# A change to a kernel

A Trainium2 kernel in raw Bass. Each change is traced through the code before it is run; then its result is given, and at the end why.

## The inputs

From the reference program:

~~~python
kernel_name = 'mk_macaron_d1_jaxref_r4_e3b5d6'
~~~

The reference program's inputs, by name, type and shape:

~~~text
L0_attn_x: float32 [2, 1024, 512]
L0_attn_Wq: float32 [512, 512]
L0_attn_Wk: float32 [512, 512]
L0_attn_Wv: float32 [512, 256]
L0_attn_Wgk1: float32 [512, 16]
L0_attn_Wgk2: float32 [16, 512]
L0_attn_bgk2: float32 [512]
L0_attn_Wg: float32 [512, 256]
L0_attn_Wnorm: float32 [64]
L0_attn_Wo: float32 [256, 512]
L0_ffn_gate_w: float32 [64, 512]
L0_ffn_mask_up_w: float32 [8, 512, 8]
L0_ffn_gate_proj_w: float32 [8, 352, 512]
L0_ffn_up_proj_w: float32 [8, 352, 512]
L0_ffn_down_proj_w: float32 [8, 512, 352]
L0_ffn_inv_map: int32 [8, 8]
~~~

## The kernel

This version passes the check below. Parts that the changes do not touch are left out, as marked.

~~~python
from contextlib import ExitStack
import numpy as np
import concourse.bass as bass
from concourse import mybir
ALU = mybir.AluOpType
ACT = mybir.ActivationFunctionType
AX = mybir.AxisListType
F32 = mybir.dt.float32
F32R = mybir.dt.float32r
I32 = mybir.dt.int32
P = 128
TOK = 2048
D = 512
KC = D // P
NB = 512
BLOCKS = TOK // NB
NT = NB // P
E = 64
HE = E // 2
G = 8
GS = E // G
I = 352
HALF = G * I // 2 // P
CH = 2 * HALF
TOPK = 8
H = 4
DV = 64
LOW = 16
CK = 64
NCK = NB // CK
EPS = 1e-5
SCALE = float(P) ** -0.5
NORM = 1.0 / 16.0
GW = 2 * P * KC
W_LO, W_M, WW = GW, 2 * GW, 2 * GW + 2 * P
SLABS = 7
S_V, S_G, S_QK, S_WO = 0, 1, 2, 6
PHASES = 8
BLK = (0, 1, 2, 0, 3, 1, 2, 3)
FINAL = (False, False, False, True, False, True, True, True)
ATT = {1: 0, 2: 1, 4: 2, 5: 3}
LN_R = (0, 1, 3, 5, 6, 8, 10, 11)
LN_T = (2, 4, 7, 9)
SLOTS = 3 * CH
def phase_a(b):
    return BLK.index(b)
def att_phase(t):
    return (1, 2, 4, 5)[t]
def build(nc, x, wgu, wdn, wat, w_gate, w_mup, w_gk1, w_gk2, bgk, wnorm, inv, c_id, c_mask, c_reset, c_iota, out):
    with ExitStack() as ctx:
        def sb(name, shape, dt=F32):
            return ctx.enter_context(nc.sbuf_tensor(name, shape, dt))
        def sem(name):
            return ctx.enter_context(nc.semaphore(name))
        scr_w = nc.dram_tensor("scr_w", (CH, P, WW), F32, kind="Internal").ap()
        scr_d = nc.dram_tensor("scr_d", (CH, P, 2 * D), F32, kind="Internal").ap()
        scr_s = nc.dram_tensor("scr_s", (2, G, NB), F32, kind="Internal").ap()
        scr_t = nc.dram_tensor("scr_t", (SLABS, P, 2 * GW), F32, kind="Internal").ap()
# ... lines 59 to 62 left out
        x_hi = sb("x_hi", [P, 2, KC, NB], F32R)
        x_lo = sb("x_lo", [P, 2, KC, NB], F32R)
# ... lines 65 to 72 left out
        gate_s = sb("gate_s", [P, KC, 2 * E], F32R)
        k1_s = sb("k1_s", [P, KC, P], F32R)
        gk2_s = sb("gk2_s", [P, D], F32R)
        zs = sb("zs", [P, NB], F32R)
        og = sb("og", [P, 2, 2, 2, P], F32R)
        bias = sb("bias", [P, H])
        wn = sb("wn", [P, DV])
        ident = sb("ident", [P, P])
        reset = sb("reset", [P, NB])
        perm = sb("perm", [E, E])
        perm_i = sb("perm_i", [E, E], I32)
        perm_w = sb("perm_w", [E, E])
        iota = sb("iota", [E, 1])
        stats = sb("stats", [P, NT, 6])
        mv = sb("mv", [P, NT, 2])
# ... lines 88 to 118 left out
        raw_k2 = k2t[:].rearrange("p a b -> p (a b)")
        xn = o_all[:].rearrange("p (a b) c -> p a (b c)", a=2)
        tb_flat = tb[:].rearrange("p a b -> p (a b)")
        r_a, r_b, r_c = (tb_flat[:, i * NT * E:(i + 1) * NT * E].rearrange("p (t e) -> p t e", t=NT) for i in range(3))
        route = tb_flat[:, 3 * NT * E:3 * NT * E + NT * 2 * P].rearrange("p (t c) -> p t c", t=NT)
        w_eT = tb_flat[0:E, 3 * NT * E + NT * 2 * P:3 * NT * E + NT * 2 * P + NB]
        e_pos, e_neg, e_rest = tb[:, 0:2, :], tb[:, 2:4, :], tb[:, 4:6, :]
        zmin, spl = tb[:, 0:4, :], b_all
        bank = [ctx.enter_context(nc.psum_tensor(f"bank{i}", [P, NB], F32)) for i in range(8)]
        YB, GB, UB, W0, W1 = bank[0:4], bank[4], bank[5], bank[6], bank[7]
        ld_id, ld_gate, ld_mup, ld_perm, ld_const, ld_mask = (
            sem(n) for n in ("ld_id", "ld_gate", "ld_mup", "ld_perm", "ld_const", "ld_mask"))
        ld_x = [sem(f"ld_x{i}") for i in range(5)]
        ld_x0 = [sem(f"ld_x0_{i}") for i in range(NT)]
        gate_hi_ok, gate_ok, decay_hi, decay_ok = (sem(n) for n in ("gate_hi_ok", "gate_ok", "decay_hi", "decay_ok"))
        raw_gu_in = [sem(f"raw_gu_in{i}") for i in range(2)]
        raw_d_in = [sem(f"raw_d_in{i}") for i in range(2)]
        raw_t_in = sem("raw_t_in")
        w_in = [sem(f"w_in{i}") for i in range(2)]
        d_in = [sem(f"d_in{i}") for i in range(2)]
        t_in = [sem(f"t_in{i}") for i in range(2)]
        st_w = [sem(f"st_w{i}") for i in range(2)]
# ... lines 141 to 147 left out
        pool_init, setup_hi, setup_lo, perm_ok = (sem(n) for n in ("pool_init", "setup_hi", "setup_lo", "perm_ok"))
        zero_ok = sem("zero_ok")
        g_ok, u_ok, d_used, sig_ok, t1_ok, t2_ok, a_hi_ok, a_lo_ok, x_ok = (
            sem(n) for n in ("g_ok", "u_ok", "d_used", "sig_ok", "t1_ok", "t2_ok", "a_hi_ok", "a_lo_ok", "x_ok"))
        stats_ok, mv_ok, ve_ok, rstd_ok, xn_ok, xT_ok, x_hi_ok, x_lo_ok = (
            sem(n) for n in ("stats_ok", "mv_ok", "ve_ok", "rstd_ok", "xn_ok", "xT_ok", "x_hi_ok", "x_lo_ok"))
        logit_ok, logit_cp, rmax_ok, exp_ok, top_ok, wT_ok, wT_cp, flat_ok, gmax_ok, gexp_ok, route_ok, routeT_ok, route_cp = (
            sem(n) for n in ("logit_ok", "logit_cp", "rmax_ok", "exp_ok", "top_ok", "wT_ok", "wT_cp", "flat_ok", "gmax_ok",
                             "gexp_ok", "route_ok", "routeT_ok", "route_cp"))
        dve_step = sem("dve_step")
        v_mm, g_mm, vt_ok, gt_ok, gtw_ok, z1_ok, zs_hi_ok, zs_ok, z_mm, zmin_ok, zabs_ok, zexp_ok, zln_ok = (
            sem(n) for n in ("v_mm", "g_mm", "vt_ok", "gt_ok", "gtw_ok", "z1_ok", "zs_hi_ok", "zs_ok", "z_mm", "zmin_ok",
                             "zabs_ok", "zexp_ok", "zln_ok"))
        scan_ok, rest_ok, e_ok, q_mm, k_mm, q_cp, k_cp, qe_ok, kd_ok, k2_ok = (
            sem(n) for n in ("scan_ok", "rest_ok", "e_ok", "q_mm", "k_mm", "q_cp", "k_cp", "qe_ok", "kd_ok", "k2_ok"))
        k2T_ok, k2_cp, sc_ok, sc_cp, sc_mask, upd_ok, state_ok, o_ok, o_cp, ms_ok, rr_ok, og_ok = (
            sem(n) for n in ("k2T_ok", "k2_cp", "sc_ok", "sc_cp", "sc_mask", "upd_ok", "state_ok", "o_ok", "o_cp", "ms_ok",
                             "rr_ok", "og_ok"))
        ogT_ok, og_hi_ok, og_lo_ok, wo_ok, x2_ok = (sem(n) for n in ("ogT_ok", "og_hi_ok", "og_lo_ok", "wo_ok", "x2_ok"))
        x_t = x.rearrange("(b t p) d -> b p t d", p=P, t=NT)
        out_t = out.rearrange("(b t p) d -> b p t d", p=P, t=NT)
        N_CONST = 10
        def wait(eng, s, v):
            if v > 0:
                eng.wait_ge(s, v)
        def cols(i, n=P):
            return slice(i * n, (i + 1) * n)
        def xr(b):
            return x_res[:, b % 3, :, :]
        def tr_bank(p, i):
            return YB[i] if p == 0 else W1
        def router_src(p):
            return q_all[:] if p == phase_a(3) else xr(BLK[p])
        def group_rows(c):
            j, half = c // 2, c % 2
            ends = [r for r in range(32, P, 32) if (j * P + r) % I == 0]
            return [(half * (G // 2) + (j * P + r0) // I, r0, r1) for r0, r1 in zip([0] + ends, ends + [P])]
        def s_fill(n):
            return 16 * sum(len(group_rows(i % CH)) for i in range(n % 2, n + 1, 2))
        def slab_at(t, s):
            n = t * SLABS + s
            return n % 2, n // 2 + 1
        block = ctx.enter_context(nc.Block())
        @block.sync
        def _(sp):
            def raw(c):
# ... lines 194 to 198 left out
            def raw_slab(s):
                wait(sp, t_lo_ok, s)
                sp.dma_start(raw_t, wat[s]).then_inc(raw_t_in, 16)
# ... lines 202 to 207 left out
            def load_d(p, c):
                n, half = p * CH + c, c % 2
                if p == 1 and c < 2:
                    sp.wait_ge(st_d[half], 16 * HALF)
                sp.wait_ge(d_used, n - 1)
                sp.dma_start(dt[:, half, :].bitcast(F32), scr_d[c]).then_inc(d_in[half], 16)
            for i in range(NT):
# ... lines 215 to 258 left out
            def store_d(c):
                pool.wait_ge(d_lo_ok, c + 1)
                pool.dma_start(scr_d[c], dt[:, c % 2, :].bitcast(F32)).then_inc(st_d[c % 2], 16)
            def store_t(s):
                pool.wait_ge(t_lo_ok, s + 1)
                pool.dma_start(scr_t[s], tw[:, s % 2, :].bitcast(F32)).then_inc(st_t[s % 2], 16)
            def load_t(t, s):
                slot, fill = slab_at(t, s)
                pool.dma_start(tw[:, slot, :].bitcast(F32), scr_t[s]).then_inc(t_in[slot], 16)
# ... lines 268 to 300 left out
            def rms(t, h):
                pool.wait_ge(ms_ok, t * H + h + 1)
                nc.gpsimd.tensor_tensor(rr[:], ms[:], mhalf[:], ALU.pow).then_inc(rr_ok, 1)
            def store_out(p):
                for i in range(NT):
                    pool.wait_ge(x_ok, p * NT + i + 1)
                    pool.dma_start(out_t[BLK[p]][:, i, :], xr(BLK[p])[:, i, :]).then_inc(st_out[i], 16)
# ... lines 308 to 333 left out
        def _(act):
            def copy(dst, src):
                return nc.scalar.activation(dst, src, ACT.Copy)
            def gu_hi(c):
                half = c % 2
                act.wait_ge(raw_gu_in[half], 16 * (c // 2 + 1))
                wait(act, u_ok, c - 1)
                wait(act, st_w[half], 16 * (c // 2))
                copy(wt[:, half, 0:GW], raw_gu[:, half, :]).then_inc(gu_hi_ok, 1)
            def d_hi(c):
                half = c % 2
                act.wait_ge(raw_d_in[half], 16 * (c // 2 + 1))
                wait(act, d_used, c - 1)
                wait(act, st_d[half], 16 * (c // 2))
                copy(dt[:, half, 0:D], raw_d[:, half, :]).then_inc(d_hi_ok, 1)
            def t_hi(s):
                act.wait_ge(raw_t_in, 16 * (s + 1))
                wait(act, st_t[s % 2], 16 * (s // 2))
                copy(tw[:, s % 2, 0:GW], raw_t).then_inc(t_hi_ok, 1)
            def m_top(c):
                act.wait_ge(m_raw_ok, c + 1)
                wait(act, u_ok, c - 1)
                wait(act, st_w[c % 2], 16 * (c // 2))
                copy(wt[:, c % 2, W_M:WW], m_raw).then_inc(m_top_ok, 1)
            def hi(r, i, s, b):
                act.wait_ge(xT_ok, r * NT + i + 1)
                copy(x_hi[:, s, :, cols(i)], b[:].rearrange("p (k c) -> p k c", k=KC)).then_inc(x_hi_ok, 1)
            def router(p, k):
                r = LN_R[p]
                if k in (32, 33, 35, 36):
                    i = (32, 33, 35, 36).index(k)
                    if i == 0 and p:
                        wait(act, u_ok, (p - 1) * CH)
                        if p - 1 in ATT:
                            act.wait_ge(k_mm, (ATT[p - 1] + 1) * H)
                    hi(r, i, p % 2, tr_bank(p, i))
                elif k == 38:
                    act.wait_ge(logit_ok, p + 1)
                    if p - 1 in ATT:
                        act.wait_ge(k2_ok, 2 * ATT[p - 1] + 2)
                    copy(r_a, W1[:].rearrange("p (t c) -> p t c", t=NT)[:, :, 0:E]).then_inc(logit_cp, 1)
                elif k == 39:
                    act.wait_ge(rmax_ok, p + 1)
                    nc.scalar.activation(r_b, r_b, ACT.Exp).then_inc(exp_ok, 1)
                elif k == 43:
                    act.wait_ge(wT_ok, p + 1)
                    copy(w_eT, W1[0:E, :]).then_inc(wT_cp, 1)
                elif k == 45:
                    act.wait_ge(gmax_ok, p + 1)
                    nc.scalar.activation(r_b, r_b, ACT.Exp).then_inc(gexp_ok, 1)
                elif k in (49, 50, 51):
                    i = k - 49
                    act.wait_ge(routeT_ok, p * 3 + i + 1)
                    if i == 0:
                        wait(act, u_ok, (p - 1) * CH)
                    b = YB[i + 1] if p == 0 else W1
                    if i < 2:
                        copy(softT[:, p % 2, i, :], b[:]).then_inc(route_cp, 1)
                    else:
                        wait(act, st_s, 16 * p)
                        copy(scal_row[:], b[0:G, :]).then_inc(route_cp, 1)
                        act.wait_ge(route_cp, 3 * (p + 1))
                        act.dma_start(scr_s[p % 2], scal_row[:]).then_inc(st_s, 16)
            def exps(t, pair):
                hs = slice(2 * pair, 2 * pair + 2)
                act.wait_ge(scan_ok, t * H + 2 * pair + 2)
                act.wait_ge(rest_ok, 2 * t + pair + 1)
                act.wait_ge(scan_ok, (t + 1) * H)
                wait(act, k2_ok, 2 * t + pair)
                nc.scalar.activation(e_pos, b_all[:, hs, :], ACT.Exp, scale=NORM).then_inc(e_ok, 1)
                nc.scalar.activation(e_neg, b_all[:, hs, :], ACT.Exp, scale=-NORM).then_inc(e_ok, 1)
                nc.scalar.activation(e_rest, e_rest, ACT.Exp, scale=NORM).then_inc(e_ok, 1)
            def attention(t, k, q):
# ... lines 407 to 412 left out
                elif k == 14:
                    act.wait_ge(z1_ok, t + 1)
                    wait(act, z_mm, t * H)
                    copy(zs[:], W1[:]).then_inc(zs_hi_ok, 1)
                elif k in (16, 17, 18, 19):
                    h = k - 16
                    act.wait_ge(z_mm, t * H + h + 1)
                    act.wait_ge(zmin_ok, t * H + h + 1)
                    if h == 0:
                        wait(act, sc_ok, t * H)
                    nc.scalar.activation(spl[:, h, :], (W1, W0)[h % 2][:], ACT.Abs, bias=bias[:, h:h + 1]).then_inc(zabs_ok, 1)
                    if h == H - 1:
                        act.wait_ge(zabs_ok, (t + 1) * H)
# ... lines 426 to 435 left out
                elif 22 <= k <= 29:
                    h = (k - 22) // 2
                    if k % 2 == 0:
                        act.wait_ge(q_mm, t * H + h + 1)
                        wait(act, o_ok, t * H)
                        copy(q_all[:, h, :], W1[:]).then_inc(q_cp, 1)
                    else:
                        act.wait_ge(k_mm, t * H + h + 1)
                        wait(act, k2T_ok, t * H)
                        copy(k_all[:, h, :], W0[:]).then_inc(k_cp, 1)
                    if k in (25, 29):
                        exps(t, k // 28)
                if k >= 30 and (k - 30) // 6 < H:
                    h = (k - 30) // 6
                    if (k - 30) % 6 == 0:
                        act.wait_ge(k2T_ok, t * H + h + 1)
                        wait(act, upd_ok, t * H + h)
                        copy(k2t[:], W0[:].rearrange("p (t c) -> p t c", t=NT)).then_inc(k2_cp, 1)
                    elif (k - 30) % 6 == 1:
                        act.wait_ge(sc_ok, t * H + h + 1)
                        wait(act, o_ok, t * H + h - 1)
                        if t == 0 and h == 0:
                            act.wait_ge(zero_ok, 3)
                        b = W0[:].rearrange("p (t c) -> p t c", t=NT)
                        copy(scm[0:CK, h % 2, :, 0:CK], b[0:CK, :, 0:CK])
                        copy(scm[CK:P, h % 2, :, CK:P], b[CK:P, :, CK:P]).then_inc(sc_cp, 1)
                if k in (40, 46, 52, 58):
                    h = (k - 40) // 6
# ... lines 464 to 467 left out
                    copy(o_all[0:CK, :, cols(h, DV)], b[0:CK, :, 0:DV])
                    copy(o_all[CK:P, :, cols(h, DV)], b[CK:P, :, DV:2 * DV]).then_inc(o_cp, 1)
                elif k in (61, 62, 63, 64):
                    i = k - 61
                    act.wait_ge(ogT_ok, t * NT + i + 1)
                    wait(act, wo_ok, t * NT + i - 1)
                    copy(og[:, i % 2, 0, :, :], W1[:, 0:2 * P].rearrange("p (v c) -> p v c", v=2)).then_inc(og_hi_ok, 1)
            def pieces(n):
                q, k = n // SLOTS, n % SLOTS
                if q in ATT:
                    attention(ATT[q], k, q)
                if q + 1 < PHASES:
                    router(q + 1, k)
            def load_s(n):
                p, c = n // CH, n % CH
                if c < 2:
                    act.wait_ge(st_s, 16 * (p + 1))
                for g, r0, r1 in group_rows(c):
                    act.dma_start(s_bc[r0:r1, n % 2, :], scr_s[p % 2, g, :].partition_broadcast(r1 - r0)).then_inc(s_in[n % 2], 16)
            def silu(n):
                act.wait_ge(g_ok, n + 1)
                wait(act, t1_ok, n)
                nc.scalar.activation(sig[:], GB[:], ACT.Silu).then_inc(sig_ok, 1)
            def round_a(n):
                act.wait_ge(t2_ok, n + 1)
                wait(act, d_used, n - 1)
                copy(a_hi[:, n % 2, :], act_t[:]).then_inc(a_hi_ok, 1)
            def decay_weights():
                act.wait_ge(ld_const, 16 * N_CONST)
                act.wait_ge(zero_ok, 1)
                k1v = k1_s[:].rearrange("p k (r a e) -> p k r a e", r=4, a=2)
                copy(k1v[:, :, :, 0, :], raw_k1.unsqueeze(2).broadcast_to([P, KC, 4, LOW]))
                copy(gk2_s[:], raw_k2).then_inc(decay_hi, 1)
            act.dma_start(ident[:], c_id).then_inc(ld_id, 16)
            act.dma_start(raw_gate, w_gate).then_inc(ld_gate, 16)
            act.dma_start(raw_mup.rearrange("p k h e -> p k (h e)"), w_mup).then_inc(ld_mup, 16)
# ... lines 504 to 507 left out
            act.wait_ge(ld_gate, 16)
            copy(gate_s[:, :, 0:E], raw_gate).then_inc(gate_hi_ok, 1)
            router(0, 35)
            router(0, 36)
# ... lines 512 to 524 left out
                router(0, k)
            m_top(0)
            for k in range(43, SLOTS):
                router(0, k)
            load_s(0)
            load_s(1)
            d_hi(0)
            for p in range(PHASES):
                for c in range(CH):
                    n = p * CH + c
                    silu(n)
                    pieces(3 * n)
                    pieces(3 * n + 1)
                    round_a(n)
                    if n + 2 < PHASES * CH:
                        load_s(n + 2)
                    if n == 1:
                        decay_weights()
                    pieces(3 * n + 2)
                    if p == 0:
                        if c + 2 < CH:
                            gu_hi(c + 2)
                        if c + 1 < CH:
                            m_top(c + 1)
                            d_hi(c + 1)
                        if c % 2 == 0 and c // 2 - 1 in range(SLABS):
                            t_hi(c // 2 - 1)
        @block.vector
        def _(dve):
            def tt(dst, a, b, op):
                return nc.vector.tensor_tensor(dst, a, b, op)
            steps = [0]
            def step(ins):
                steps[0] += 1
                ins.then_inc(dve_step, 1)
                dve.wait_ge(dve_step, steps[0])
            def bcast(ap, n):
                return ap.unsqueeze(len(ap.shape)).broadcast_to(list(ap.shape) + [n])
            def gu_lo(c):
                half = c % 2
                dve.wait_ge(gu_hi_ok, c + 1)
                tt(wt[:, half, W_LO:W_M], raw_gu[:, half, :], wt[:, half, 0:GW].bitcast(F32), ALU.subtract).then_inc(gu_lo_ok, 1)
            def d_lo(c):
                half = c % 2
                dve.wait_ge(d_hi_ok, c + 1)
                tt(dt[:, half, D:2 * D], raw_d[:, half, :], dt[:, half, 0:D].bitcast(F32), ALU.subtract).then_inc(d_lo_ok, 1)
            def t_lo(s):
                dve.wait_ge(t_hi_ok, s + 1)
                tt(tw[:, s % 2, GW:2 * GW], raw_t, tw[:, s % 2, 0:GW].bitcast(F32), ALU.subtract).then_inc(t_lo_ok, 1)
            def m_mask(c):
                dve.wait_ge(m_mm, c + 1)
                wait(dve, m_ok, c)
                if c == 0:
                    dve.wait_ge(ld_mask, 16)
                tt(m_raw.rearrange("p (a c) -> p a c", a=2), W0[:, 0:2 * P].rearrange("p (a c) -> p a c", a=2),
                   mask[:, c // 2, :].unsqueeze(1).broadcast_to([P, 2, P]), ALU.mult).then_inc(m_raw_ok, 1)
            def m_rest(c):
                half = c % 2
                dve.wait_ge(m_top_ok, c + 1)
                rows = slice(E, E + HE)
                tt(wt[rows, half, W_M:WW], m_raw[rows, :], wt[rows, half, W_M:WW].bitcast(F32),
                   ALU.subtract).then_inc(m_ok, 1)
            def stats_of(r, i, src):
                nc.vector.bn_stats(stats[:, i, :], src[:, i, :]).then_inc(stats_ok, 1)
                dve.wait_ge(stats_ok, r * NT + i + 1)
                nc.vector.bn_aggr(mv[:, i, :], stats[:, i, :]).then_inc(mv_ok, 1)
            def norm(r, i, src):
                dve.wait_ge(mv_ok, r * NT + i + 1)
                dve.wait_ge(rstd_ok, r * NT + i + 1)
                wait(dve, xT_ok, r * NT + i - 1)
                nc.vector.tensor_scalar(xn[:, i % 2, :], src[:, i, :], mv[:, i, 0:1], rstd[:, i:i + 1],
                                        ALU.subtract, ALU.mult).then_inc(xn_ok, 1)
            def low(r, i, s, b):
                dve.wait_ge(x_hi_ok, r * NT + i + 1)
                tt(x_lo[:, s, :, cols(i)], b[:].rearrange("p (k c) -> p k c", k=KC),
                   x_hi[:, s, :, cols(i)].bitcast(F32), ALU.subtract).then_inc(x_lo_ok, 1)
            def router(p, k):
                r, src = LN_R[p], router_src(p)
                r_g = [v.rearrange("p t (g s) -> p (t g) s", g=G) for v in (r_a, r_b, r_c)]
                mx, sm = r_m[:, 0:NT], r_s[:, 0:NT]
                if k == 28:
                    if not FINAL[p]:
                        dve.wait_ge(ld_x[BLK[p]], 16)
                    else:
                        dve.wait_ge(x2_ok, (BLK[p] + 1) * NT)
                    for i in range(NT):
                        stats_of(r, i, src)
                elif k == 31:
                    norm(r, 0, src)
                    norm(r, 1, src)
                elif k in (32, 33, 35, 36):
                    i = (32, 33, 35, 36).index(k)
                    low(r, i, p % 2, tr_bank(p, i))
                    if i < 2:
                        norm(r, i + 2, src)
                elif k == 38:
                    dve.wait_ge(logit_cp, p + 1)
                    step(tt(r_a, W1[:].rearrange("p (t c) -> p t c", t=NT)[:, :, E:2 * E], r_a, ALU.add))
                    step(nc.vector.tensor_reduce(mx, r_a, AX.X, ALU.max))
                    tt(r_b, r_a, bcast(mx, E), ALU.subtract).then_inc(rmax_ok, 1)
                elif k == 41:
                    dve.wait_ge(exp_ok, p + 1)
                    step(nc.vector.tensor_reduce(sm, r_b, AX.X, ALU.add))
                    step(nc.vector.reciprocal(sm, sm))
                    step(tt(r_a, r_b, bcast(sm, E), ALU.mult))
                    for i in range(NT):
                        ins = nc.vector.max(top[:, i, :], r_a[:, i, :])
                    step(ins)
                    for i in range(NT):
                        ins = nc.vector.match_replace(r_b[:, i, :], top[:, i, :], r_a[:, i, :], 0.0)
                    step(ins)
                    tt(r_c, r_a, r_b, ALU.subtract).then_inc(top_ok, 1)
                elif k == 44:
                    dve.wait_ge(flat_ok, p + 1)
                    step(nc.vector.tensor_copy(r_c, W1[:, 0:NT * E].rearrange("p (t e) -> p t e", t=NT)))
                    step(nc.vector.tensor_scalar(r_a, r_c, 0.0, -1e9, ALU.is_equal, ALU.mult))
                    step(tt(r_a, r_a, r_c, ALU.add))
                    step(nc.vector.tensor_reduce(r_m[:], r_g[0], AX.X, ALU.max))
                    tt(r_g[1], r_g[0], bcast(r_m[:], GS), ALU.subtract).then_inc(gmax_ok, 1)
                elif k == 46:
                    dve.wait_ge(gexp_ok, p + 1)
                    step(nc.vector.tensor_reduce(r_s[:], r_g[1], AX.X, ALU.add))
                    step(nc.vector.reciprocal(r_s[:], r_s[:]))
                    step(tt(r_g[0], r_g[1], bcast(r_s[:], GS), ALU.mult))
                    soft = r_a.rearrange("p t (h e) -> p t h e", h=2)
                    rs = route[:, :, 0:2 * P].rearrange("p t (h c) -> p t h c", h=2)
                    step(nc.vector.tensor_copy(rs[:, :, :, 0:HE].bitcast(F32R), soft))
                    tt(rs[:, :, :, HE:2 * HE], soft, rs[:, :, :, 0:HE], ALU.subtract)
                    nc.vector.tensor_copy(rs[:, :, :, 2 * HE:3 * HE], rs[:, :, :, 0:HE])
                    nc.vector.tensor_copy(rs[:, :, :, 3 * HE:4 * HE], rs[:, :, :, 0:HE])
                    nc.vector.tensor_reduce(scal[:].rearrange("p t g -> p (t g)"), r_g[2], AX.X, ALU.add).then_inc(route_ok, 1)
            def products(t, pair):
                hs = slice(2 * pair, 2 * pair + 2)
                dve.wait_ge(e_ok, 6 * t + 3 * pair + 3)
                dve.wait_ge(q_cp, t * H + 2 * pair + 2)
                dve.wait_ge(k_cp, t * H + 2 * pair + 2)
                nc.vector.tensor_copy(dec[:, hs, :], e_pos.rearrange("p h (c s) -> p h c s", s=CK)[:, :, :, CK - 1])
                nc.vector.scalar_tensor_tensor(q_all[:, hs, :], q_all[:, hs, :], SCALE, e_pos, ALU.mult, ALU.mult).then_inc(qe_ok, 1)
                tt(b_all[:, hs, :], k_all[:, hs, :], e_neg, ALU.mult).then_inc(kd_ok, 1)
                tt(k_all[:, hs, :], k_all[:, hs, :], e_rest, ALU.mult).then_inc(k2_ok, 1)
            def rest(t, pair):
                hs = slice(2 * pair, 2 * pair + 2)
                dve.wait_ge(scan_ok, t * H + 2 * pair + 2)
                b4 = b_all[:, hs, :].rearrange("p h (c s) -> p (h c) s", s=CK)
                tt(e_rest.rearrange("p h (c s) -> p (h c) s", s=CK), b4[:, :, CK - 1:CK].broadcast_to([P, 2 * NCK, CK]), b4,
                   ALU.subtract).then_inc(rest_ok, 1)
            def state_of(t, h):
                u = W0[:].rearrange("p (c v) -> p c v", v=DV)
                wait(dve, o_ok, t * H + h - 1)
                if t % 2 == 0:
                    step(nc.vector.memset(state[:, h % 2, 0, :], 0.0))
                else:
                    step(nc.vector.tensor_copy(state[:, h % 2, 0, :], carry[:, h, :]))
                dve.wait_ge(upd_ok, t * H + h + 1)
                for c in range(NCK):
                    new = state[:, h % 2, c + 1, :] if c + 1 < NCK else carry[:, h, :]
                    ins = nc.vector.scalar_tensor_tensor(new, state[:, h % 2, c, :], dec[:, h, c:c + 1], u[:, c, :], ALU.mult, ALU.add)
                    if c + 1 < NCK:
                        step(ins)
                    else:
                        ins.then_inc(state_ok, 1)
            def mean_square(t, h):
                o_h = o_all[:, :, cols(h, DV)]
                dve.wait_ge(o_cp, t * H + h + 1)
                wait(dve, og_ok, t * H + h)
                step(tt(sq[:], o_h, o_h, ALU.mult))
                step(nc.vector.tensor_reduce(ms[:], sq[:], AX.X, ALU.add))
                nc.vector.tensor_scalar(ms[:], ms[:], 1.0 / DV, EPS, ALU.mult, ALU.add).then_inc(ms_ok, 1)
# ... lines 693 to 699 left out
            def attention(t, k, q):
# ... lines 701 to 724 left out
                elif k == 14:
                    dve.wait_ge(zs_hi_ok, t + 1)
                    tt(zs[2 * LOW:4 * LOW, :], W1[2 * LOW:4 * LOW, :], zs[2 * LOW:4 * LOW, :].bitcast(F32),
                       ALU.subtract).then_inc(zs_ok, 1)
                elif k in (16, 17, 18, 19):
                    h = k - 16
                    dve.wait_ge(z_mm, t * H + h + 1)
                    if h == 0:
                        dve.wait_ge(routeT_ok, 3 * (q + 1))
                    nc.vector.tensor_scalar(zmin[:, h, :], (W1, W0)[h % 2][:], bias[:, h:h + 1], 0.0, ALU.add,
                                            ALU.min).then_inc(zmin_ok, 1)
# ... lines 736 to 739 left out
                elif k in (22, 23):
                    for h in (2 * k - 44, 2 * k - 43):
                        nc.vector.tensor_tensor_scan(b_all[:, h, :], reset[:], zmin[:, h, :], 0.0, ALU.mult, ALU.add).then_inc(scan_ok, 1)
                elif k == 24:
                    rest(t, 0)
                elif k == 26:
                    products(t, 0)
                    dve.wait_ge(k2_ok, 2 * t + 1)
                    rest(t, 1)
                elif k == 30:
                    products(t, 1)
                if k in (32, 38, 44, 50):
                    state_of(t, (k - 32) // 6)
                if k in (40, 46, 52, 58):
                    mean_square(t, (k - 40) // 6)
                if k in (42, 48, 54, 60):
                    gated(t, (k - 42) // 6)
                if k in (61, 62, 63, 64):
                    i = k - 61
                    dve.wait_ge(og_hi_ok, t * NT + i + 1)
                    tt(og[:, i % 2, 1, :, :], W1[:, 0:2 * P].rearrange("p (v c) -> p v c", v=2),
                       og[:, i % 2, 0, :, :].bitcast(F32), ALU.subtract).then_inc(og_lo_ok, 1)
                if k in (62, 63, 64, 65):
                    i = k - 62
                    dve.wait_ge(wo_ok, t * NT + i + 1)
                    tt(xb[:, i, :], W0[:], xb[:, i, :], ALU.add).then_inc(x2_ok, 1)
            def flush(p):
                xb = xr(BLK[p])
                dve.wait_ge(d_used, (p + 1) * CH)
                if p == phase_a(3):
                    dve.wait_ge(ld_x[4], 16)
                elif FINAL[p]:
                    dve.wait_ge(x2_ok, (BLK[p] + 1) * NT)
                elif p:
                    dve.wait_ge(ld_x[BLK[p]], 16)
                for i in range(NT):
                    nc.vector.scalar_tensor_tensor(xb[:, i, :], YB[i][:], 0.5, xb[:, i, :], ALU.mult, ALU.add).then_inc(x_ok, 1)
            def pieces(n):
                q, k = n // SLOTS, n % SLOTS
                if q == PHASES:
                    return
                if k == 2 and q:
                    flush(q - 1)
                if q in ATT:
                    attention(ATT[q], k, q)
                if q + 1 < PHASES:
                    router(q + 1, k)
            def gate(n):
                dve.wait_ge(u_ok, n + 1)
                wait(dve, a_lo_ok, n)
                dve.wait_ge(sig_ok, n + 1)
                tt(act_t[:], UB[:], sig[:], ALU.mult).then_inc(t1_ok, 1)
                dve.wait_ge(t1_ok, n + 1)
                dve.wait_ge(s_in[n % 2], s_fill(n))
                tt(act_t[:], s_bc[:, n % 2, :], act_t[:], ALU.mult).then_inc(t2_ok, 1)
            def rest_a(n):
                dve.wait_ge(t2_ok, n + 1)
                dve.wait_ge(a_hi_ok, n + 1)
                tt(a_lo[:, n % 2, :], act_t[:], a_hi[:, n % 2, :].bitcast(F32), ALU.subtract).then_inc(a_lo_ok, 1)
            def decay_rests():
                dve.wait_ge(decay_hi, 1)
                k1v = k1_s[:].rearrange("p k (r a e) -> p k r a e", r=4, a=2)
                tt(k1v[:, :, :, 1, :], raw_k1.unsqueeze(2).broadcast_to([P, KC, 4, LOW]), k1v[:, :, :, 0, :].bitcast(F32), ALU.subtract)
                rows = slice(4 * LOW, 6 * LOW)
                tt(gk2_s[rows, :], raw_k2[rows, :], gk2_s[rows, :].bitcast(F32), ALU.subtract).then_inc(decay_ok, 1)
            def first_stats(i):
                dve.wait_ge(ld_x0[i], 16)
                stats_of(LN_R[0], i, xr(0))
# ... lines 808 to 813 left out
            for i in range(NT):
# ... lines 815 to 817 left out
                if i == 2:
                    dve.wait_ge(gate_hi_ok, 1)
                    tt(gate_s[:, :, E:2 * E], raw_gate, gate_s[:, :, 0:E].bitcast(F32), ALU.subtract).then_inc(gate_ok, 1)
            dve.wait_ge(setup_hi, 2)
            for half in range(2):
                mp = mup[:, half, :, :].rearrange("p k (r e) -> p k r e", r=4)
                tt(mp[:, :, 3, :], raw_mup[:, :, half, :], mp[:, :, 0, :].bitcast(F32), ALU.subtract).then_inc(setup_lo, 1)
            gu_lo(0)
            gu_lo(1)
            dve.wait_ge(ld_perm, 32)
            nc.vector.tensor_copy(perm_w[:], perm_i[:]).then_inc(perm_ok, 1)
            dve.wait_ge(perm_ok, 1)
            nc.vector.tensor_scalar(perm[:], perm_w[:], 0.0, float(E), ALU.is_lt, ALU.mult).then_inc(perm_ok, 1)
            dve.wait_ge(perm_ok, 2)
            tt(perm[:], perm[:], perm_w[:], ALU.add).then_inc(perm_ok, 1)
            dve.wait_ge(perm_ok, 3)
            nc.vector.tensor_scalar(perm[:], perm[:], iota[:, 0:1], None, ALU.is_equal).then_inc(perm_ok, 1)
            for k in range(37, 43):
                router(0, k)
            m_mask(0)
            router(0, 43)
            router(0, 44)
            m_rest(0)
            for k in range(45, SLOTS):
                router(0, k)
            d_lo(0)
            for p in range(PHASES):
                for c in range(CH):
                    n = p * CH + c
                    gate(n)
                    pieces(3 * n + 1)
                    rest_a(n)
                    if n == 1:
                        decay_rests()
                    pieces(3 * n + 2)
                    if p == 0:
                        if c + 1 < CH:
                            m_mask(c + 1)
                            m_rest(c + 1)
                        if c + 2 < CH:
                            gu_lo(c + 2)
                        if c + 1 < CH:
                            d_lo(c + 1)
                        if c % 2 == 0 and c // 2 - 1 in range(SLABS):
                            t_lo(c // 2 - 1)
                    pieces(3 * n + 3)
            flush(PHASES - 1)
        @block.tensor
        def _(pe):
            mm = nc.tensor.matmul
            def three(dst, w, xs, start, stop):
                (wh, wl), (xh, xl) = w, xs
                mm(dst, wh, xh, start=start, stop=False)
                mm(dst, wl, xh, start=False, stop=False)
                return mm(dst, wh, xl, start=False, stop=stop)
            def xk(s, k, c=slice(0, NB)):
                return x_hi[:, s, k, c], x_lo[:, s, k, c]
            def turn(r, i, b):
                pe.wait_ge(xn_ok, r * NT + i + 1)
                for k in range(KC):
                    ins = nc.tensor.transpose(b[:, cols(k)], xn[:, i % 2, cols(k)], ident[:])
                ins.then_inc(xT_ok, 1)
            def router(p, k):
                r, s = LN_R[p], p % 2
                if k in (32, 33, 35, 36):
                    i = (32, 33, 35, 36).index(k)
                    if i == 0 and p:
                        pe.wait_ge(route_cp, 3 * p)
                        done = sum(q < p - 1 for q in ATT)
                        wait(pe, og_lo_ok, done * NT)
                        if p - 1 in ATT:
                            pe.wait_ge(q_cp, (ATT[p - 1] + 1) * H)
                    elif p:
                        pe.wait_ge(x_lo_ok, r * NT + i)
                    turn(r, i, tr_bank(p, i))
                elif k == 38:
                    pe.wait_ge(x_lo_ok, (r + 1) * NT)
                    for i in range(NT):
                        for kk in range(KC):
                            mm(W1[:, cols(i)], x_hi[:, s, kk, cols(i)], gate_s[:, kk, :], start=(kk == 0), stop=False)
                            ins = mm(W1[:, cols(i)], x_lo[:, s, kk, cols(i)], gate_s[:, kk, :], start=False, stop=(kk == KC - 1))
                    ins.then_inc(logit_ok, 1)
                elif k == 43:
                    pe.wait_ge(top_ok, p + 1)
                    for i in range(NT):
                        ins = nc.tensor.transpose(W1[0:E, cols(i)], r_c[:, i, :], ident[:])
                    ins.then_inc(wT_ok, 1)
                elif k == 44:
                    pe.wait_ge(wT_cp, p + 1)
                    for i in range(NT):
                        ins = mm(W1[:, cols(i, E)], w_eT[:, cols(i)], perm[:], start=True, stop=True)
                    ins.then_inc(flat_ok, 1)
                elif k in (49, 50, 51):
                    i = k - 49
                    pe.wait_ge(route_ok, p + 1)
                    if p:
                        if i == 0:
                            pe.wait_ge(gmax_ok, p + 1)
                        else:
                            pe.wait_ge(route_cp, 3 * p + i)
                    b = YB[i + 1] if p == 0 else W1
                    for j in range(NT):
                        if i < 2:
                            ins = nc.tensor.transpose(b[:, cols(j)], route[:, j, cols(i)], ident[:])
                        else:
                            ins = nc.tensor.transpose(b[0:G, cols(j)], scal[:, j, :], ident[:])
                    ins.then_inc(routeT_ok, 1)
            def attention(t, k, q):
                r, s = LN_T[t], (q + 1) % 2
# ... lines 927 to 965 left out
                elif k in (16, 17, 18, 19):
# ... lines 967 to 971 left out
                    else:
                        pe.wait_ge(zabs_ok, t * H + h - 1)
                    mm((W1, W0)[h % 2][:], gk2_s[:, cols(h)], zs[:], start=True, stop=True).then_inc(z_mm, 1)
                elif k in (20, 21):
                    n = k - 20
# ... lines 977 to 990 left out
                    hi, lo = slab(S_QK + h)
                    for kk in range(KC):
                        c = cols(is_k)
                        ins = three(b[:], (hi[:, kk, c], lo[:, kk, c]), xk(s, kk), kk == 0, kk == KC - 1)
                    ins.then_inc(done, 1)
                if k >= 30 and (k - 30) // 6 < H:
                    h, m = (k - 30) // 6, (k - 30) % 6
                    if m == 0:
                        pe.wait_ge(k2_ok, 2 * t + h // 2 + 1)
                        if h == 0:
                            pe.wait_ge(k_cp, (t + 1) * H)
                        elif h == 1:
                            pe.wait_ge(state_ok, t * H + 1)
# ... lines 1004 to 1053 left out
            def pieces(n):
                q, k = n // SLOTS, n % SLOTS
                if q in ATT:
                    attention(ATT[q], k, q)
                if q + 1 < PHASES:
                    router(q + 1, k)
            def weights(c):
                w = wt[:, c % 2, :]
                hi, lo = (w[:, i * GW:(i + 1) * GW].rearrange("p (k c) -> p k c", k=KC) for i in range(2))
                return hi, lo, w[:, W_M:WW]
            def masked(c):
                pe.wait_ge(gu_lo_ok, c + 1)
                wait(pe, m_raw_ok, c)
                hi, lo, _ = weights(c)
                for k in range(KC):
                    mm(W0[:, 0:2 * P], mup[:, c % 2, k, :], hi[:, k, :], start=(k == 0), stop=False)
                    ins = mm(W0[:, 0:2 * P], mup[:, c % 2, k, :], lo[:, k, :], start=False, stop=(k == KC - 1))
                ins.then_inc(m_mm, 1)
            def main(b, c0, p, c):
                hi, lo, _ = weights(c)
                for k in range(KC):
                    three(b[:], (hi[:, k, c0:c0 + P], lo[:, k, c0:c0 + P]), xk(p % 2, k), k == 0, False)
# ... lines 1076 to 1085 left out
            def down(n):
# ... lines 1087 to 1091 left out
                if c == 0 and p:
                    pe.wait_ge(x_ok, p * NT)
                pe.wait_ge(a_lo_ok, n + 1)
                w = dt[:, c % 2, :]
                for i in range(NT):
                    ins = three(YB[i][:], (a_hi[:, n % 2, cols(i)], a_lo[:, n % 2, cols(i)]), (w[:, 0:D], w[:, D:2 * D]), c == 0, c == CH - 1)
                ins.then_inc(d_used, 1)
            pe.wait_ge(ld_id, 16)
            for k in range(32, 37):
                router(0, k)
            pe.wait_ge(gate_ok, 1)
            router(0, 38)
            pe.wait_ge(setup_lo, 2)
            masked(0)
            main(GB, 0, 0, 0)
            main(UB, P, 0, 0)
            pe.wait_ge(perm_ok, 4)
            for k in range(43, SLOTS):
                router(0, k)
            for p in range(PHASES):
                if p == 0:
                    pe.wait_ge(x_lo_ok, NT)
                else:
                    pe.wait_ge(x_lo_ok, (LN_R[p] + 1) * NT)
                pe.wait_ge(route_cp, 3 * (p + 1))
                for c in range(CH):
                    n = p * CH + c
# ... lines 1119 to 1135 left out
def kernel(**inputs):
# ... lines 1137 to 1139 left out
    def fold(w):
        return w.reshape(-1, P, w.shape[1]).transpose(1, 0, 2)
    def inner(w):
        return w.reshape(2, HALF, P, KC, P).transpose(0, 1, 4, 3, 2)
# ... lines 1144 to 1170 left out
    args = [nc.dram_tensor(k, v.shape, mybir.dt.from_np(v.dtype), kind="ExternalInput").ap() for k, v in arrays.items()]
    out = nc.dram_tensor("out", (TOK, D), F32, kind="ExternalOutput").ap()
# ... lines 1173 to 1176 left out
~~~

## The check

Each version is built for the chip and then run in the instruction-level simulator with its race detector on. The run must end, and the outputs must be finite and agree with the reference within bounds. A version can fail by a data race, a semaphore race, a deadlock, NaN or inf, wrong values, a read of memory that it has not written, or a refusal by the build. The simulator fills memory that was never written with NaN and refuses most reads of bytes that still belong to an earlier tile. The race detector takes semaphore waits and drains, with what follows from them, as order. Queue order serves between TensorE's matmuls and transposes, except in the row-tile case below; on another engine it does not order a compute instruction's write after an earlier compute instruction's read, whatever the distance. It also counts as data races, when nothing orders them, two engines on one PSUM bank and 32-partition quadrant, reads included; two matmuls from different row tiles of one tiling mode into one bank and quadrant; and two Pool instructions in which different Q7 cores both read or both write the same 16 partitions, the cores being counted from each operand's start partition. A wait on an engine's compute instruction covers its earlier compute instructions. Most reads of SBUF or PSUM bytes last written under another tensor's name are refused, padding included.

## Change 1, to the kernel above

~~~diff
--- before.py
+++ after.py
@@ -78,6 +78,7 @@
         bias = sb("bias", [P, H])
         wn = sb("wn", [P, DV])
         ident = sb("ident", [P, P])
+        fold_m = sb("fold_m", [P, E])
         reset = sb("reset", [P, NB])
         perm = sb("perm", [E, E])
         perm_i = sb("perm_i", [E, E], I32)
@@ -122,6 +123,7 @@
         r_a, r_b, r_c = (tb_flat[:, i * NT * E:(i + 1) * NT * E].rearrange("p (t e) -> p t e", t=NT) for i in range(3))
         route = tb_flat[:, 3 * NT * E:3 * NT * E + NT * 2 * P].rearrange("p (t c) -> p t c", t=NT)
         w_eT = tb_flat[0:E, 3 * NT * E + NT * 2 * P:3 * NT * E + NT * 2 * P + NB]
+        lgT = tb_flat[:, 3 * NT * E + NT * 2 * P + NB:3 * NT * E + NT * 2 * P + 2 * NB]
         e_pos, e_neg, e_rest = tb[:, 0:2, :], tb[:, 2:4, :], tb[:, 4:6, :]
         zmin, spl = tb[:, 0:4, :], b_all
         bank = [ctx.enter_context(nc.psum_tensor(f"bank{i}", [P, NB], F32)) for i in range(8)]
@@ -131,6 +133,7 @@
         ld_x = [sem(f"ld_x{i}") for i in range(5)]
         ld_x0 = [sem(f"ld_x0_{i}") for i in range(NT)]
         gate_hi_ok, gate_ok, decay_hi, decay_ok = (sem(n) for n in ("gate_hi_ok", "gate_ok", "decay_hi", "decay_ok"))
+        fold_ok = sem("fold_ok")
         raw_gu_in = [sem(f"raw_gu_in{i}") for i in range(2)]
         raw_d_in = [sem(f"raw_d_in{i}") for i in range(2)]
         raw_t_in = sem("raw_t_in")
@@ -151,8 +154,8 @@
             sem(n) for n in ("g_ok", "u_ok", "d_used", "sig_ok", "t1_ok", "t2_ok", "a_hi_ok", "a_lo_ok", "x_ok"))
         stats_ok, mv_ok, ve_ok, rstd_ok, xn_ok, xT_ok, x_hi_ok, x_lo_ok = (
             sem(n) for n in ("stats_ok", "mv_ok", "ve_ok", "rstd_ok", "xn_ok", "xT_ok", "x_hi_ok", "x_lo_ok"))
-        logit_ok, logit_cp, rmax_ok, exp_ok, top_ok, wT_ok, wT_cp, flat_ok, gmax_ok, gexp_ok, route_ok, routeT_ok, route_cp = (
-            sem(n) for n in ("logit_ok", "logit_cp", "rmax_ok", "exp_ok", "top_ok", "wT_ok", "wT_cp", "flat_ok", "gmax_ok",
+        logit_ok, logit_cp, folded, rmax_ok, exp_ok, top_ok, wT_ok, wT_cp, flat_ok, gmax_ok, gexp_ok, route_ok, routeT_ok, route_cp = (
+            sem(n) for n in ("logit_ok", "logit_cp", "folded", "rmax_ok", "exp_ok", "top_ok", "wT_ok", "wT_cp", "flat_ok", "gmax_ok",
                              "gexp_ok", "route_ok", "routeT_ok", "route_cp"))
         dve_step = sem("dve_step")
         v_mm, g_mm, vt_ok, gt_ok, gtw_ok, z1_ok, zs_hi_ok, zs_ok, z_mm, zmin_ok, zabs_ok, zexp_ok, zln_ok = (
@@ -163,6 +166,7 @@
         k2T_ok, k2_cp, sc_ok, sc_cp, sc_mask, upd_ok, state_ok, o_ok, o_cp, ms_ok, rr_ok, og_ok = (
             sem(n) for n in ("k2T_ok", "k2_cp", "sc_ok", "sc_cp", "sc_mask", "upd_ok", "state_ok", "o_ok", "o_cp", "ms_ok",
                              "rr_ok", "og_ok"))
+        y_ok = sem("y_ok")
         ogT_ok, og_hi_ok, og_lo_ok, wo_ok, x2_ok = (sem(n) for n in ("ogT_ok", "og_hi_ok", "og_lo_ok", "wo_ok", "x2_ok"))
         x_t = x.rearrange("(b t p) d -> b p t d", p=P, t=NT)
         out_t = out.rearrange("(b t p) d -> b p t d", p=P, t=NT)
@@ -184,6 +188,8 @@
             return [(half * (G // 2) + (j * P + r0) // I, r0, r1) for r0, r1 in zip([0] + ends, ends + [P])]
         def s_fill(n):
             return 16 * sum(len(group_rows(i % CH)) for i in range(n % 2, n + 1, 2))
+        def step_of(k):
+            return {31: 5, 32: 1, 33: 2}.get(k, (k - 30) % 6)
         def slab_at(t, s):
             n = t * SLABS + s
             return n % 2, n // 2 + 1
@@ -371,8 +377,8 @@
                     act.wait_ge(logit_ok, p + 1)
                     if p - 1 in ATT:
                         act.wait_ge(k2_ok, 2 * ATT[p - 1] + 2)
-                    copy(r_a, W1[:].rearrange("p (t c) -> p t c", t=NT)[:, :, 0:E]).then_inc(logit_cp, 1)
-                elif k == 39:
+                    copy(lgT, W1[:]).then_inc(logit_cp, 1)
+                elif k == 40:
                     act.wait_ge(rmax_ok, p + 1)
                     nc.scalar.activation(r_b, r_b, ACT.Exp).then_inc(exp_ok, 1)
                 elif k == 43:
@@ -446,12 +452,12 @@
                     if k in (25, 29):
                         exps(t, k // 28)
                 if k >= 30 and (k - 30) // 6 < H:
-                    h = (k - 30) // 6
-                    if (k - 30) % 6 == 0:
+                    h, m = (k - 30) // 6, step_of(k)
+                    if m == 0:
                         act.wait_ge(k2T_ok, t * H + h + 1)
                         wait(act, upd_ok, t * H + h)
                         copy(k2t[:], W0[:].rearrange("p (t c) -> p t c", t=NT)).then_inc(k2_cp, 1)
-                    elif (k - 30) % 6 == 1:
+                    elif m == 1:
                         act.wait_ge(sc_ok, t * H + h + 1)
                         wait(act, o_ok, t * H + h - 1)
                         if t == 0 and h == 0:
@@ -528,11 +534,12 @@
                 router(0, k)
             load_s(0)
             load_s(1)
-            d_hi(0)
             for p in range(PHASES):
                 for c in range(CH):
                     n = p * CH + c
                     silu(n)
+                    if p == 0 and 0 < c < CH - 1:
+                        gu_hi(c + 1)
                     pieces(3 * n)
                     pieces(3 * n + 1)
                     round_a(n)
@@ -540,15 +547,13 @@
                         load_s(n + 2)
                     if n == 1:
                         decay_weights()
-                    pieces(3 * n + 2)
                     if p == 0:
-                        if c + 2 < CH:
-                            gu_hi(c + 2)
-                        if c + 1 < CH:
-                            m_top(c + 1)
-                            d_hi(c + 1)
+                        d_hi(c)
                         if c % 2 == 0 and c // 2 - 1 in range(SLABS):
                             t_hi(c // 2 - 1)
+                    pieces(3 * n + 2)
+                    if p == 0 and c + 1 < CH:
+                        m_top(c + 1)
         @block.vector
         def _(dve):
             def tt(dst, a, b, op):
@@ -617,11 +622,13 @@
                     low(r, i, p % 2, tr_bank(p, i))
                     if i < 2:
                         norm(r, i + 2, src)
-                elif k == 38:
-                    dve.wait_ge(logit_cp, p + 1)
-                    step(tt(r_a, W1[:].rearrange("p (t c) -> p t c", t=NT)[:, :, E:2 * E], r_a, ALU.add))
-                    step(nc.vector.tensor_reduce(mx, r_a, AX.X, ALU.max))
-                    tt(r_b, r_a, bcast(mx, E), ALU.subtract).then_inc(rmax_ok, 1)
+                elif k == 39:
+                    dve.wait_ge(folded, p + 1)
+                    if p - 1 in ATT:
+                        dve.wait_ge(k2_ok, 2 * ATT[p - 1] + 2)
+                    logits = W1[:, 0:NT * E].rearrange("p (t e) -> p t e", t=NT)
+                    step(nc.vector.tensor_reduce(mx, logits, AX.X, ALU.max))
+                    tt(r_b, logits, bcast(mx, E), ALU.subtract).then_inc(rmax_ok, 1)
                 elif k == 41:
                     dve.wait_ge(exp_ok, p + 1)
                     step(nc.vector.tensor_reduce(sm, r_b, AX.X, ALU.add))
@@ -748,8 +755,8 @@
                     rest(t, 1)
                 elif k == 30:
                     products(t, 1)
-                if k in (32, 38, 44, 50):
-                    state_of(t, (k - 32) // 6)
+                if k >= 30 and (k - 30) // 6 < H and step_of(k) == 2:
+                    state_of(t, (k - 30) // 6)
                 if k in (40, 46, 52, 58):
                     mean_square(t, (k - 40) // 6)
                 if k in (42, 48, 54, 60):
@@ -765,7 +772,6 @@
                     tt(xb[:, i, :], W0[:], xb[:, i, :], ALU.add).then_inc(x2_ok, 1)
             def flush(p):
                 xb = xr(BLK[p])
-                dve.wait_ge(d_used, (p + 1) * CH)
                 if p == phase_a(3):
                     dve.wait_ge(ld_x[4], 16)
                 elif FINAL[p]:
@@ -773,6 +779,10 @@
                 elif p:
                     dve.wait_ge(ld_x[BLK[p]], 16)
                 for i in range(NT):
+                    if i + 1 < NT:
+                        dve.wait_ge(y_ok, p * (NT - 1) + i + 1)
+                    else:
+                        dve.wait_ge(d_used, (p + 1) * CH)
                     nc.vector.scalar_tensor_tensor(xb[:, i, :], YB[i][:], 0.5, xb[:, i, :], ALU.mult, ALU.add).then_inc(x_ok, 1)
             def pieces(n):
                 q, k = n // SLOTS, n % SLOTS
@@ -825,6 +835,8 @@
             gu_lo(0)
             gu_lo(1)
             dve.wait_ge(ld_perm, 32)
+            dve.wait_ge(ld_id, 16)
+            tt(fold_m[:], ident[:, 0:E], ident[:, E:P], ALU.add).then_inc(fold_ok, 1)
             nc.vector.tensor_copy(perm_w[:], perm_i[:]).then_inc(perm_ok, 1)
             dve.wait_ge(perm_ok, 1)
             nc.vector.tensor_scalar(perm[:], perm_w[:], 0.0, float(E), ALU.is_lt, ALU.mult).then_inc(perm_ok, 1)
@@ -840,26 +852,24 @@
             m_rest(0)
             for k in range(45, SLOTS):
                 router(0, k)
-            d_lo(0)
             for p in range(PHASES):
                 for c in range(CH):
                     n = p * CH + c
+                    if p == 0 and 0 < c < CH - 1:
+                        gu_lo(c + 1)
                     gate(n)
                     pieces(3 * n + 1)
                     rest_a(n)
                     if n == 1:
                         decay_rests()
-                    pieces(3 * n + 2)
                     if p == 0:
-                        if c + 1 < CH:
-                            m_mask(c + 1)
-                            m_rest(c + 1)
-                        if c + 2 < CH:
-                            gu_lo(c + 2)
-                        if c + 1 < CH:
-                            d_lo(c + 1)
+                        d_lo(c)
                         if c % 2 == 0 and c // 2 - 1 in range(SLABS):
                             t_lo(c // 2 - 1)
+                    pieces(3 * n + 2)
+                    if p == 0 and c + 1 < CH:
+                        m_mask(c + 1)
+                        m_rest(c + 1)
                     pieces(3 * n + 3)
             flush(PHASES - 1)
         @block.tensor
@@ -892,11 +902,15 @@
                     turn(r, i, tr_bank(p, i))
                 elif k == 38:
                     pe.wait_ge(x_lo_ok, (r + 1) * NT)
+                    for kk in range(KC):
+                        mm(W1[:], gate_s[:, kk, :], x_hi[:, s, kk, :], start=(kk == 0), stop=False)
+                        ins = mm(W1[:], gate_s[:, kk, :], x_lo[:, s, kk, :], start=False, stop=(kk == KC - 1))
+                    ins.then_inc(logit_ok, 1)
+                elif k == 39:
+                    pe.wait_ge(logit_cp, p + 1)
                     for i in range(NT):
-                        for kk in range(KC):
-                            mm(W1[:, cols(i)], x_hi[:, s, kk, cols(i)], gate_s[:, kk, :], start=(kk == 0), stop=False)
-                            ins = mm(W1[:, cols(i)], x_lo[:, s, kk, cols(i)], gate_s[:, kk, :], start=False, stop=(kk == KC - 1))
-                    ins.then_inc(logit_ok, 1)
+                        ins = mm(W1[:, cols(i, E)], lgT[:, cols(i)], fold_m[:], start=True, stop=True)
+                    ins.then_inc(folded, 1)
                 elif k == 43:
                     pe.wait_ge(top_ok, p + 1)
                     for i in range(NT):
@@ -994,7 +1008,7 @@
                         ins = three(b[:], (hi[:, kk, c], lo[:, kk, c]), xk(s, kk), kk == 0, kk == KC - 1)
                     ins.then_inc(done, 1)
                 if k >= 30 and (k - 30) // 6 < H:
-                    h, m = (k - 30) // 6, (k - 30) % 6
+                    h, m = (k - 30) // 6, step_of(k)
                     if m == 0:
                         pe.wait_ge(k2_ok, 2 * t + h // 2 + 1)
                         if h == 0:
@@ -1095,6 +1109,8 @@
                 w = dt[:, c % 2, :]
                 for i in range(NT):
                     ins = three(YB[i][:], (a_hi[:, n % 2, cols(i)], a_lo[:, n % 2, cols(i)]), (w[:, 0:D], w[:, D:2 * D]), c == 0, c == CH - 1)
+                    if c == CH - 1 and i + 1 < NT:
+                        ins.then_inc(y_ok, 1)
                 ins.then_inc(d_used, 1)
             pe.wait_ge(ld_id, 16)
             for k in range(32, 37):
@@ -1103,6 +1119,8 @@
             router(0, 38)
             pe.wait_ge(setup_lo, 2)
             masked(0)
+            pe.wait_ge(fold_ok, 1)
+            router(0, 39)
             main(GB, 0, 0, 0)
             main(UB, P, 0, 0)
             pe.wait_ge(perm_ok, 4)
~~~

### Trace

1. The diff in order.
- New SBUF `fold_m` [128,64], 256 B per partition. New view `lgT`, `tb_flat` columns 2304 to 2816. New semaphores `fold_ok`, `folded`, `y_ok`.
- `step_of(k)` remaps attention steps 31, 32, 33 on ACT, DVE and PE.
- ACT router: k 38 copies all of W1 to `lgT`; Exp moves from k 39 to k 40.
- ACT loop: `gu_hi(c + 1)` after `silu`, `d_hi(c)` and `t_hi` before `pieces(3n+2)`, `m_top` last; the prologue `d_hi(0)` goes.
- DVE: logits are read from W1 at k 39; `state_of` follows `step_of`; `flush` waits per bank; `fold_m` is built; `gu_lo`, `d_lo`, `t_lo` move to match ACT.
- PE: k 38 computes transposed logits, k 39 folds; `down` increments `y_ok`; the prologue runs `router(0, 39)`.

2. Is the new logit arithmetic equal? `mm(W1[:], gate_s[:, kk, :], x_hi[:, s, kk, :])` gives gate_s.T @ x, 128 rows (64 hi, 64 lo) by 512 tokens, exactly one 2 KiB bank. One group, start at kk 0. The fold takes `lgT[:, cols(i)]` as lhsT, so token p gets sum over c of lgT[c,p] * fold_m[c,e]. `fold_m` is ident[:,0:64] + ident[:,64:128], hence 1 at c = e and c = 64 + e: hi plus lo. Output columns i*64 to i*64+64 match `W1[:, 0:NT * E]`. The values agree. The fold is an ordinary fp32 product like `w_eT` with `perm`.

3. Does `lgT` fit? 3*4*64 = 768, plus 1024, plus 512 gives 2304; the end is 2816. `e_rest = tb[:, 4:6, :]` shows at least 3072 columns. `w_eT` ends at 2304, so neither it nor `route` overlaps.

4. Does `lgT` collide with `e_rest` (2048 to 3072)? In phase q = p-1 in ATT, ACT waits `k2_ok >= 2t + 2` before the copy; that is the second `products`, whose last instruction reads `e_rest`. The next writer of those bytes is `rest` in a later phase, on DVE, which has waited `folded`, and that follows PE's reads. For the next ACT write, ACT has waited `rmax_ok`, issued after `folded`. Closed both ways.

5. DVE writes `r_b` at k 39 over `e_pos` bytes. Same-queue order would not cover a write after a read. The added `dve.wait_ge(k2_ok, 2 * ATT[p - 1] + 2)` does, and the `step` on the reduction covers all earlier DVE instructions for p-1 outside ATT. `r_a` is now first written at k 41, after two steps there. No reader of the old `r_a` logits remains.

6. W1 in order: PE 38, `logit_ok`, ACT read, `logit_cp`, PE fold, `folded`, DVE reads, then PE at k 43 waits `top_ok`. The removed DVE wait on `logit_cp` is implied by `folded`. The reduction and subtraction each have one PSUM tensor input, legal for VectorE. Each bank transfer between engines has a semaphore, which is what the PSUM page of the Trainium skill asks for.

7. Does k 39 deadlock? Piece 39 on DVE runs at the end of n = 12, before `gate(13)`. `folded` needs PE piece 39 and ACT piece 38, the latter in n = 12 after `round_a(12)`. PE's loop is left out, but piece 33 already has this shape: DVE `low` at the end of n = 10 waits `x_hi_ok`, which waits PE's turn in piece 33. So PE reaches a 3n piece without `gate(n)`. Exp at 40 is in ACT's n = 13 before `round_a(13)`; DVE 41 comes after `rest_a(13)`. Consistent.

8. Prologue. DVE builds `fold_m` after `ld_id` 16, and PE waits `fold_ok` after `masked(0)`, which needs only `gu_lo_ok` 1, issued earlier by DVE. DVE's loop 37 to 42 contains 39. ACT's corresponding loop bounds are left out; whether it includes 40 is not visible. The aliases of `raw_gate`, `raw_mup` and `m_raw` are also left out, so a clash with `lgT` cannot be decided.

9. `step_of`: k 30 to 35 gives 0, 5, 1, 2, 4, 5. Step 3 vanishes for head 0 and 5 occurs twice. Do printed users suffer? ACT has 0 and 1, DVE has 2; heads 1 to 3 are unchanged (36, 37, 38 and so on). DVE `state_of(t,0)` at 33 waits `upd_ok`; PE's step 2 is also at 33, ahead of its router turn. ACT's next k2t copy at 36 waits `upd_ok`. PE's steps 3 to 5 are not printed. Output products for head 3 must fall outside this block, since ACT copies them at k 58, so a use of step 3 is not indicated.

10. Weight pipeline, CH = 22. `gu_hi(c+1)` for c 1 to 20 gives chunks 2 to 21; 0 and 1 stay in the prologue. At c = 1: `silu(1)` needs g_ok 2, which rests on m_ok 2 from the end of c = 0; then `gu_hi(2)` waits u_ok 1 and st_w[0] 16. DVE does `gu_lo(2)` before `gate(1)`, and `masked(2)` follows. At c = 10, chunk 11 waits u_ok 10. At c = 20, chunk 21 waits u_ok 20. The overwritten half is free each time.

11. `d_hi(c)` for c 0 to 21: chunk 0 has no reuse wait; chunk 2 waits d_used 1 and st_d[0] 16; chunk 21 waits d_used 20, already passed by `round_a(21)`. `d_lo(21)` now falls in the last chunk. Could an attention write of phase 1 overrun `raw_d`? DVE's piece 66 is later in its queue; ACT's and PE's links involve unprinted `down` and attention lines. Not decidable, like SP's order of raw chunks against slabs: `t_hi(0)` in c = 2 now follows `d_hi(2)` instead of `d_hi(3)`. A raw(4) before slab 0 would need d_lo_ok 3, done by `d_lo(2)` just before.

12. `flush`: y_ok rises three per phase on banks 0 to 2. Phase p waits 3p + 1, 3p + 2, 3p + 3, then `d_used` 22(p+1) for bank 3. For p = 0: 1, 2, 3, 22; for p = 7: 22, 23, 24, 176. Each bank is complete at its increment because matmuls complete in program order. PE's later overwrite waits `x_ok` at p*NT. Different banks do not collide.

13. Weighing: no printed line fails. The riskiest new access is the `lgT` write over `e_rest`, closed by `act.wait_ge(k2_ok, 2 * ATT[p - 1] + 2)`. What remains is the retimed loading against unprinted SP, Pool and PE loops, where a deadlock or race would be the likely form. The forecast is a pass.

Verdict before the run: it passes the check (chance of passing: 77 in 100).

### Result

The version passed the check. It also gave the right result on a Trainium2 chip.

## Why change 1 passed

A near version failed with a data race:

~~~text
PsumBankConflict: PSUM bank conflict (core 0): Activation READ(bank6) and the earlier PE WRITE(bank6) both use PSUM bank 6, partitions 0-31, and nothing orders them: the earlier instruction is PE instruction #1730 and engine Activation is only synchronized with PE instructions through #1713.
Prior Instruction I-9253 :  PE Matmult out=[dt.float32@bank6_set+384:[[512, 128], [1, 128]]] in=[dt.float32@ident_set:[[128, 128], [1, 128]], dt.float32@k_all_set+384:[[2048, 128], [1, 128]]] start_tensor_calc=True stop_tensor_calc=True is_transpose=True tile_size=(128, 128) tile_position=(0, 0)  update:S[k2T_ok]++1
[cut]
~~~

From that version to this one:

~~~diff
--- before.py
+++ after.py
@@ -190,5 +190,5 @@
             return 16 * sum(len(group_rows(i % CH)) for i in range(n % 2, n + 1, 2))
         def step_of(k):
-            return (k - 30) % 6 - (31 <= k < 36)
+            return {31: 5, 32: 1, 33: 2}.get(k, (k - 30) % 6)
         def slab_at(t, s):
             n = t * SLABS + s
~~~

The map `{31: 5, 32: 1, 33: 2}.get(k, (k - 30) % 6)` could most easily have broken the counting. For k 30 to 35 it yields 0, 5, 1, 2, 4, 5, so head 0 meets step 0 once. ACT's `act.wait_ge(k2T_ok, t * H + h + 1)` then names the only increment for that head.

The near version's `(k - 30) % 6 - (31 <= k < 36)` yields 0, 0, 1, 2, 3, 4. PE writes the k2 transposes into W0 again at k 31, and ACT copies again, still waiting for t * H + 1, a count that piece 30's increment already met. The message shows PE #1730, a transpose from `k_all` (head 0, last 128 columns) that increments `k2T_ok`, while ACT is ordered only through #1713. The cut message does not name the ACT read; likely it is the first `copy(k2t[:], ...)` out of W0.

The deciding rule, in the check and in the Trainium skill's PSUM page, is that two engines may not access one bank and quadrant unordered. A counted wait does not cover what the engine issues after the increment it counts: here ACT is ordered with PE only through #1713. Step 5 occurs twice for head 0, but no printed ACT or DVE branch uses it; PE's branches after m == 0 are left out.

The trace in hindsight. Step 9 came nearest: it lists 0, 5, 1, 2, 4, 5 correctly and checks ACT and DVE, but does not say that step 0 occurring once is what keeps the `k2T_ok` count true. Step 13 put the main risk at `lgT` instead. Step 9's "PE's step 2 is also at 33, ahead of its router turn" relies partly on PE branches left out. Step 7's PE loop, step 10's `g_ok` resting on `m_ok`, and step 11's raw-load order also rest on left-out lines. The pass settles, for the simulator, the doubts of step 8 (aliases, ACT's prologue bounds), the repeated step 5 and the retimed loads; the chip run gave the right result.

To carry over. When steps counted by semaphores are renumbered, list the full map on each engine and check that every step that increments a counted semaphore still occurs exactly as often per head as the waits assume.
